# Layer-0 linear attention: values projected per token and K-transpose-V accumulated per head in a single PSUM bank, with the matching weight, bias and finishing code

A Trainium2 kernel in Tile, reviewed for correctness before it was run.

## The reference

~~~python
import numpy as np
import jax
import jax.numpy as jnp
def _softmax(x, axis=-1):
    return jax.nn.softmax(x, axis=axis)
def _gelu(x):
    return jax.nn.gelu(x, approximate=True)
def _silu(x):
    return jax.nn.silu(x)
def _sigmoid(x):
    return jax.nn.sigmoid(x)
def _layernorm(x, axis=-1, eps=1e-5):
    m = jnp.mean(x, axis=axis, keepdims=True)
    v = jnp.var(x, axis=axis, keepdims=True)
    return (x - m) / jnp.sqrt(v + eps)
def _scatter_add(tgt, idx, src, axis=0):
    return tgt.at[idx].add(src)
def _segment_sum(src, seg, n):
    return jax.ops.segment_sum(src, seg, n)
kernel_name = 'mk_conv_preact_d2_conv_nchw384_34d6cf'
def setup_inputs(seed: int = 0):
    np.random.seed(seed)
    _w = jnp.asarray
    def _rec_inputs():
        import jax
        import jax.numpy as jnp
        _gk = jax.random.key(seed)
        x = -0.0004039 + 1 * jax.random.normal(jax.random.fold_in(_gk, 1), (8, 384, 64, 64), jnp.float32)
        return x
    x = _rec_inputs()
    def _L0_conv_setup():
        import jax, jax.numpy as jnp
        import numpy as np
        THETA = 10000.0
        EMBED_DIM = 384
        NUM_HEADS = 6
        def apply_rope_2d(x):
            B, C, H, W = x.shape
            dim = C // 2
            inv = 1.0 / THETA ** (jnp.arange(0, dim, 2, dtype=x.dtype) / dim)
            fh = jnp.arange(H, dtype=x.dtype)[:, None] * inv[None, :]
            fw = jnp.arange(W, dtype=x.dtype)[:, None] * inv[None, :]
            fh_flat = jnp.broadcast_to(fh[:, None, :], (H, W, dim // 2)).reshape(H * W, dim // 2)
            fw_flat = jnp.broadcast_to(fw[None, :, :], (H, W, dim // 2)).reshape(H * W, dim // 2)
            x_seq = x.reshape(B, C, H * W).transpose(0, 2, 1)
            x_h, x_w = (x_seq[..., :dim], x_seq[..., dim:])
            def apply_rotary(t, f):
                cos = jnp.repeat(jnp.cos(f), 2, axis=-1)
                sin = jnp.repeat(jnp.sin(f), 2, axis=-1)
                t1, t2 = jnp.split(t, 2, axis=-1)
                rot = jnp.concatenate([-t2, t1], axis=-1)
                return t * cos + rot * sin
            x_h = apply_rotary(x_h, fh_flat)
            x_w = apply_rotary(x_w, fw_flat)
            x_out = jnp.concatenate([x_h, x_w], axis=-1)
            return x_out.transpose(0, 2, 1).reshape(B, C, H, W)
        def conv1x1(x, W, b):
            return jnp.einsum('oc,bchw->bohw', W, x) + b[None, :, None, None]
        key = jax.random.key(seed)
        ks = jax.random.split(key, 9)
        B, C, H, W = (8, EMBED_DIM, 64, 64)
        s = 1.0 / np.sqrt(C)
        inp = {'x': jax.random.normal(ks[0], (B, C, H, W), dtype=jnp.float32)}
        for i, name in enumerate(['q', 'k', 'v', 'fc']):
            inp[f'W{name}'] = jax.random.uniform(ks[1 + 2 * i], (C, C), dtype=jnp.float32, minval=-s, maxval=s)
            inp[f'b{name}'] = jax.random.uniform(ks[2 + 2 * i], (C,), dtype=jnp.float32, minval=-s, maxval=s)
        return inp
    _L0_conv_all = _L0_conv_setup()
    _L0_conv_in = {k: v for k, v in _L0_conv_all.items() if k in ('Wq', 'bq', 'Wk', 'bk', 'Wv', 'bv', 'Wfc', 'bfc', )}
    del _L0_conv_all
    def _L1_conv_setup():
        import jax, jax.numpy as jnp
        import numpy as np
        B, DIM, H, W = (2, 384, 256, 256)
        HID = DIM * 1
        P = 8
        key = jax.random.key(seed)
        k0, k1, k2, k3, k4 = jax.random.split(key, 5)
        x = jax.random.normal(k0, (B, DIM, H, W), jnp.float32)
        fft_filter = jax.random.normal(k1, (HID, P, P // 2 + 1), jnp.float32)
        w_in = jax.random.normal(k2, (HID, DIM), jnp.float32) * (1.0 / np.sqrt(DIM))
        w_dw = jax.random.normal(k3, (HID, 1, 3, 3), jnp.float32) * (1.0 / 3.0)
        w_out = jax.random.normal(k4, (DIM, HID // 2), jnp.float32) * (1.0 / np.sqrt(HID // 2))
        return {'x': x, 'fft_filter': fft_filter, 'w_in': w_in, 'w_dw': w_dw, 'w_out': w_out}
    _L1_conv_all = _L1_conv_setup()
    _L1_conv_in = {k: v for k, v in _L1_conv_all.items() if k in ('fft_filter', 'w_in', 'w_dw', 'w_out', )}
    del _L1_conv_all
    return {
        "x": x,
        "L0_conv_Wq": _L0_conv_in["Wq"],
        "L0_conv_bq": _L0_conv_in["bq"],
        "L0_conv_Wk": _L0_conv_in["Wk"],
        "L0_conv_bk": _L0_conv_in["bk"],
        "L0_conv_Wv": _L0_conv_in["Wv"],
        "L0_conv_bv": _L0_conv_in["bv"],
        "L0_conv_Wfc": _L0_conv_in["Wfc"],
        "L0_conv_bfc": _L0_conv_in["bfc"],
        "L1_conv_fft_filter": _L1_conv_in["fft_filter"],
        "L1_conv_w_in": _L1_conv_in["w_in"],
        "L1_conv_w_dw": _L1_conv_in["w_dw"],
        "L1_conv_w_out": _L1_conv_in["w_out"],
    }
def reference(x, L0_conv_Wq, L0_conv_bq, L0_conv_Wk, L0_conv_bk, L0_conv_Wv, L0_conv_bv, L0_conv_Wfc, L0_conv_bfc, L1_conv_fft_filter, L1_conv_w_in, L1_conv_w_dw, L1_conv_w_out):
    import jax
    import jax.numpy as jnp
    def _L0_conv_ref(x, Wq, bq, Wk, bk, Wv, bv, Wfc, bfc):
        import jax, jax.numpy as jnp
        import numpy as np
        THETA = 10000.0
        EMBED_DIM = 384
        NUM_HEADS = 6
        def apply_rope_2d(x):
            B, C, H, W = x.shape
            dim = C // 2
            inv = 1.0 / THETA ** (jnp.arange(0, dim, 2, dtype=x.dtype) / dim)
            fh = jnp.arange(H, dtype=x.dtype)[:, None] * inv[None, :]
            fw = jnp.arange(W, dtype=x.dtype)[:, None] * inv[None, :]
            fh_flat = jnp.broadcast_to(fh[:, None, :], (H, W, dim // 2)).reshape(H * W, dim // 2)
            fw_flat = jnp.broadcast_to(fw[None, :, :], (H, W, dim // 2)).reshape(H * W, dim // 2)
            x_seq = x.reshape(B, C, H * W).transpose(0, 2, 1)
            x_h, x_w = (x_seq[..., :dim], x_seq[..., dim:])
            def apply_rotary(t, f):
                cos = jnp.repeat(jnp.cos(f), 2, axis=-1)
                sin = jnp.repeat(jnp.sin(f), 2, axis=-1)
                t1, t2 = jnp.split(t, 2, axis=-1)
                rot = jnp.concatenate([-t2, t1], axis=-1)
                return t * cos + rot * sin
            x_h = apply_rotary(x_h, fh_flat)
            x_w = apply_rotary(x_w, fw_flat)
            x_out = jnp.concatenate([x_h, x_w], axis=-1)
            return x_out.transpose(0, 2, 1).reshape(B, C, H, W)
        def conv1x1(x, W, b):
            return jnp.einsum('oc,bchw->bohw', W, x) + b[None, :, None, None]
        B, C, H, W = x.shape
        nh = NUM_HEADS
        hd = C // nh
        scale = hd ** (-0.5)
        q = apply_rope_2d(conv1x1(x, Wq, bq))
        k = apply_rope_2d(conv1x1(x, Wk, bk))
        v = conv1x1(x, Wv, bv)
        def to_heads(t):
            return t.reshape(B, nh, hd, H * W).transpose(0, 1, 3, 2)
        q = jax.nn.elu(to_heads(q) * scale) + 1.0
        k = jax.nn.elu(to_heads(k)) + 1.0
        v = to_heads(v)
        kv = jnp.einsum('bhnd,bhne->bhde', k, v)
        k_sum = k.sum(axis=2)
        normalizer = jnp.einsum('bhnd,bhd->bhn', q, k_sum)[..., None]
        out = jnp.einsum('bhnd,bhde->bhne', q, kv) / (normalizer + 1e-06)
        out = out.transpose(0, 1, 3, 2).reshape(B, C, H, W)
        return conv1x1(out, Wfc, bfc)
    def _L1_conv_ref(x, fft_filter, w_in, w_dw, w_out):
        import jax, jax.numpy as jnp
        import numpy as np
        B, DIM, H, W = (2, 384, 256, 256)
        HID = DIM * 1
        P = 8
        b, c, h, w = x.shape
        hid = w_in.shape[0]
        hb, wb = (h // P, w // P)
        t = jnp.einsum('bchw,oc->bohw', x, w_in)
        tp = t.reshape(b, hid, hb, P, wb, P)
        tf = jnp.fft.rfft2(tp, axes=(3, 5))
        tf = tf * fft_filter[None, :, None, :, None, :]
        tp = jnp.fft.irfft2(tf, s=(P, P), axes=(3, 5))
        t = tp.reshape(b, hid, h, w)
        t = jax.lax.conv_general_dilated(t, w_dw, window_strides=(1, 1), padding='SAME', feature_group_count=hid, dimension_numbers=('NCHW', 'OIHW', 'NCHW'))
        x1, x2 = (t[:, :hid // 2], t[:, hid // 2:])
        g = jax.nn.gelu(x1, approximate=False) * x2
        return jnp.einsum('bchw,oc->bohw', g, w_out)
    def _gn(v, G=32, eps=1e-5):
        B_, C_, H_, W_ = v.shape
        g = v.reshape(B_, G, C_ // G, H_, W_)
        m = jnp.mean(g, axis=(2, 3, 4), keepdims=True)
        s = jnp.var(g, axis=(2, 3, 4), keepdims=True)
        return ((g - m) / jnp.sqrt(s + eps)).reshape(v.shape)
    def _ln_c(v, eps=1e-6):
        m = jnp.mean(v, axis=1, keepdims=True)
        s = jnp.var(v, axis=1, keepdims=True)
        return (v - m) / jnp.sqrt(s + eps)
    def _ln_t(v, eps=1e-5):
        m = jnp.mean(v, axis=-1, keepdims=True)
        s = jnp.var(v, axis=-1, keepdims=True)
        return (v - m) / jnp.sqrt(s + eps)
    def _to_tokens(v):
        B_, C_, H_, W_ = v.shape
        return v.reshape(B_, C_, H_ * W_).transpose(0, 2, 1)
    def _from_tokens(t, like):
        B_, C_, H_, W_ = like.shape
        return t.transpose(0, 2, 1).reshape(B_, C_, H_, W_)
    x = x + _L0_conv_ref(_gn(x), L0_conv_Wq, L0_conv_bq, L0_conv_Wk, L0_conv_bk, L0_conv_Wv, L0_conv_bv, L0_conv_Wfc, L0_conv_bfc)
    x = x + _L1_conv_ref(_gn(x), L1_conv_fft_filter, L1_conv_w_in, L1_conv_w_dw, L1_conv_w_out)
    return x
_drawn_inputs = setup_inputs
def setup_inputs(seed=0):
    import zlib
    import numpy as np
    out = dict(_drawn_inputs(seed))
    spreads = {}
    factors = {'L0_conv_Wq': 8.0,
     'L0_conv_bq': 200.0,
     'L0_conv_Wk': 8.0,
     'L0_conv_bk': 200.0,
     'L0_conv_Wv': 8.0,
     'L0_conv_bv': 2.791,
     'L0_conv_Wfc': 2.776}
    for name, (base, spread) in spreads.items():
        noise = np.random.default_rng([zlib.crc32(name.encode()), seed]).standard_normal(out[name].shape)
        drawn = base * np.exp(spread * noise) if base else spread * noise
        out[name] = jnp.asarray(drawn.astype(out[name].dtype))
    for name, factor in factors.items():
        out[name] = (out[name] * factor).astype(out[name].dtype)
    return out
~~~

## The kernel before

This version passed the check below.

~~~python
from contextlib import ExitStack
import numpy as np
import concourse.bass as bass
import concourse.tile as tile
from concourse import mybir
from concourse._compat import with_exitstack
F32 = mybir.dt.float32
BF16 = mybir.dt.bfloat16
AF = mybir.ActivationFunctionType
ALU = mybir.AluOpType
P = 128
C = 384
CT = 3
H = W = 64
N = H * W
NBAND = 8
BT = N // NBAND
NH = 6
HD = 64
GROUP = C // 32
QC = 96
QRUNS = ((0, 0, 96), (192, 96, 32), (96, 128, 96), (288, 224, 32), (224, 256, 64), (320, 320, 64))
QPERM = np.concatenate([np.arange(c, c + n) for c, _, n in QRUNS])
VTILES = ((0, 1), (0, 1, 2), (1, 2))
PERM = np.r_[0:128, 192:320, 128:192, 320:384]
def shape_constants():
    f32 = np.float32
    c = {}
    grp = np.arange(C) // GROUP
    c["gmat"] = (grp[:, None] == grp[None, :]).astype(f32) / f32(GROUP)
    dim = C // 2
    inv = (1.0 / np.power(f32(10000.0), np.arange(0, dim, 2, dtype=f32) / f32(dim))).astype(f32)
    ang = (np.arange(H, dtype=f32)[:, None] * inv[None, :]).astype(f32)
    cos, sin = np.cos(ang).astype(f32), np.sin(ang).astype(f32)
    sgn = np.where(np.arange(QC) < QC // 2, -1.0, 1.0).astype(f32)
    ssin = sin * sgn[None, :]
    tok = np.arange(N).reshape(NBAND, 4, P)
    tk = np.stack([np.stack([t[tok // W], t[tok % W]], 3) for t in (cos, ssin)], 1)
    c["tk"] = np.ascontiguousarray(tk.transpose(3, 0, 1, 2, 4, 5))
    half, within = QPERM // (C // 2), QPERM % (C // 2)
    freq = within // 2
    partner_sign = np.where(within < QC, -1.0, 1.0).astype(f32)
    n = np.arange(N)
    pos = np.where(half[:, None] == 0, n[None, :] // W, n[None, :] % W)
    cq = cos[pos, freq[:, None]].reshape(CT, P, NBAND, BT)
    sq = (sin[pos, freq[:, None]] * partner_sign[:, None]).reshape(CT, P, NBAND, BT)
    c["tq"] = np.ascontiguousarray(np.stack([cq[0], sq[0], cq[1], sq[1]], 2))
    c["cq2"] = np.ascontiguousarray(cq[2, :, 0, :W])
    c["sq2"] = np.ascontiguousarray(np.roll(sq[2, :, 0, :W], 64, axis=0))
    e = np.zeros((4, 32, C), f32)
    e[:, QPERM // HD, np.arange(C)] = 1.0
    c["expand"] = e.reshape(P, C)
    c["ident"] = np.eye(P, dtype=f32)
    coefs = []
    for v in range(5):
        for u in range(8):
            if v in (0, 4):
                if u in (0, 4):
                    coefs.append((u, v, 0, 1.0))
                elif u < 4:
                    coefs += [(u, v, 0, 2.0), (u, v, 1, 2.0)]
            else:
                coefs += [(u, v, 0, 2.0), (u, v, 1, 2.0)]
    assert len(coefs) == 64
    pp, qq = np.arange(64) // 8, np.arange(64) % 8
    fwd = np.zeros((64, 64))
    bwd = np.zeros((64, 64))
    fsel = np.zeros((40, 64))
    for k, (u, v, part, a) in enumerate(coefs):
        th = 2 * np.pi * ((u * pp + v * qq) % 8) / 8
        fwd[:, k] = np.sin(th) if part else np.cos(th)
        bwd[k] = fwd[:, k] * a / 64
        if v in (0, 4):
            fsel[u * 5 + v, k] += 0.5
            fsel[(-u % 8) * 5 + v, k] += 0.5
        else:
            fsel[u * 5 + v, k] = 1.0
    two = np.eye(2)
    c["dft"] = np.kron(two, fwd).astype(f32)
    c["idft"] = np.kron(two, bwd).astype(f32)
    c["fsel"] = np.concatenate([fsel, fsel], 1).astype(f32)
    return c
@with_exitstack
def conv_blocks_kernel(ctx: ExitStack, tc: tile.TileContext, a: dict, out: bass.AP, nb: int):
    nc = tc.nc
    const = ctx.enter_context(tc.tile_pool(name="const", bufs=1))
    xp = ctx.enter_context(tc.tile_pool(name="xp", bufs=10))
    work = ctx.enter_context(tc.tile_pool(name="work", bufs=10))
    qp = ctx.enter_context(tc.tile_pool(name="qp", bufs=2))
    small = ctx.enter_context(tc.tile_pool(name="small", bufs=2))
    psum = ctx.enter_context(tc.tile_pool(name="psum", bufs=8, space=bass.MemoryType.PSUM))
    def ps_tile(name):
        return psum.tile([P, 512], F32, tag="ps", name=name)
    def w_tile(shape, name):
        return work.tile(shape, F32, tag="w", name=name)
    x_in = [a["x"][b].rearrange("(t p) n -> p t n", p=P) for b in range(nb)]
    x_out = [out[b].rearrange("(t p) n -> p t n", p=P) for b in range(nb)]
    xt = {}
    def load_x(b, j):
        if b >= nb:
            return
        t = xp.tile([P, CT, BT], F32, tag="x", name=f"x_{b}_{j}")
        nc.sync.dma_start(t, x_in[b][:, :, j * BT : (j + 1) * BT])
        xt[b, j] = t
    stats = {}
    def band_stats(b, j, layer, x_):
        if j == 0:
            stats[b, layer] = small.tile([P, CT, NBAND, 6], F32, tag=f"st{layer}", name=f"st{layer}_{b}")
        for t in range(CT):
            nc.vector.bn_stats(stats[b, layer][:, t, j, :], x_[:, t, :])
    def stream_stats(b, j):
        if b >= nb:
            return
        t = w_tile([P, CT, BT], f"xs_{b}_{j}")
        nc.sync.dma_start(t, x_in[b][:, :, j * BT : (j + 1) * BT])
        band_stats(b, j, 0, t)
    load_x(0, 0)
    def const_tile(shape, name, src):
        t = const.tile(shape, F32, tag=name, name=name)
        nc.scalar.dma_start(t, src)
        return t
    def weight(name):
        return const_tile([P, CT, C], name, a[name].rearrange("(t p) o -> p t o", p=P))
    gmat = const_tile([P, CT, C], "gmat", a["gmat"].rearrange("(t p) o -> p t o", p=P))
    ident = const_tile([P, P], "ident", a["ident"])
    bk_bc = const_tile([P, C], "bk_bc", a["bk"].partition_broadcast(P))
    for j in range(1, NBAND):
        load_x(0, j)
    bv = const_tile([1, C], "bv", a["bv"].unsqueeze(0))
    bq = const.tile([P, CT], F32, tag="bq", name="bq")
    for c0, at, n in QRUNS:
        t, p0, quarter, first = at // P, at % P, c0 // QC, c0 % QC
        nc.scalar.dma_start(bq[p0 : p0 + n, t : t + 1], a["bq"][first : first + n, quarter : quarter + 1])
    cq2 = const_tile([P, W], "cq2", a["cq2"])
    sq2 = const_tile([P, W], "sq2", a["sq2"])
    expand = const_tile([P, C], "expand", a["expand"])
    bfc = const_tile([P, CT], "bfc", a["bfc"])
    w_in = weight("w_in")
    dft = const_tile([P, P], "dft", a["dft"])
    idft = const_tile([P, P], "idft", a["idft"])
    w_dw = const_tile([P, CT, 9], "w_dw", a["w_dw"])
    w_out = const.tile([P, 2, C], F32, tag="w_out", name="w_out")
    nc.gpsimd.memset(w_out[0:64, 1, :], 0.0)
    nc.scalar.dma_start(w_out[:, 0, :], a["w_out"][0:P, :])
    nc.scalar.dma_start(w_out[64:P, 1, :], a["w_out"][P : P + 64, :])
    scale = HD ** -0.5
    bqs = const.tile([P, CT], F32, tag="bqs", name="bqs")
    nc.vector.tensor_scalar_mul(bqs, bq, scale)
    filt = const.tile([P, C], F32, tag="filt", name="filt")
    f_raw = w_tile([40, C], "f_raw")
    nc.scalar.dma_start(f_raw, a["fft_filter"])
    f_sel = w_tile([40, P], "f_sel")
    nc.scalar.dma_start(f_sel, a["fsel"])
    ps = ps_tile("ps_filt")
    nc.tensor.matmul(ps[:, :C], f_sel, f_raw, start=True, stop=True)
    nc.vector.tensor_copy(filt, ps[:, :C])
    eps = const.tile([P, 1], F32, tag="eps", name="eps")
    nc.gpsimd.memset(eps, 1e-5)
    kvt_bd = const.tile([P, CT, C], F32, tag="kvt_bd", name="kvt_bd")
    nc.gpsimd.memset(kvt_bd, 0.0)
    ks_bd = const.tile([P, CT, 32], F32, tag="ks_bd", name="ks_bd")
    nc.gpsimd.memset(ks_bd, 0.0)
    pick = const.tile([QC, P], BF16, tag="pick", name="pick")
    nc.gpsimd.memset(pick, 0.0)
    for s in range(3):
        nc.gpsimd.memset(pick[32 * s : 32 * s + 1, :], 1.0)
    ring = []
    for i in range(2):
        t = const.tile([P, CT, 10, W + 2], F32, tag=f"ring{i}", name=f"ring{i}")
        nc.gpsimd.memset(t, 0.0)
        ring.append(t)
    gated = const.tile([P, 2, BT], F32, tag="gated", name="gated")
    nc.gpsimd.memset(gated[0:64, 1, :], 0.0)
    def norm_params(b, layer):
        st = stats.pop((b, layer))
        n = f"{layer}_{b}"
        mv = small.tile([P, CT, 2], F32, tag="mv", name=f"mv{n}")
        for t in range(CT):
            nc.vector.bn_aggr(mv[:, t, :], st[:, t, :, :].rearrange("p a b -> p (a b)"))
        def group_mean(src, name):
            ps = ps_tile(name)
            for m in range(CT):
                for t in range(CT):
                    nc.tensor.matmul(
                        ps[:, m : m + 1],
                        gmat[:, t, m * P : (m + 1) * P],
                        src[:, t : t + 1],
                        start=(t == 0),
                        stop=(t == CT - 1),
                    )
            return ps[:, 0:CT]
        mean = small.tile([P, CT], F32, tag="mean", name=f"mean{n}")
        nc.vector.tensor_copy(mean, mv[:, :, 0])
        gm = small.tile([P, CT], F32, tag="gm", name=f"gm{n}")
        nc.vector.tensor_copy(gm, group_mean(mean, f"ps_m{n}"))
        d = small.tile([P, CT], F32, tag="d", name=f"d{n}")
        nc.vector.tensor_sub(d, mean, gm)
        nc.vector.tensor_mul(d, d, d)
        nc.vector.tensor_add(d, d, mv[:, :, 1])
        var = small.tile([P, CT], F32, tag="var", name=f"var{n}")
        nc.vector.tensor_scalar_add(var, group_mean(d, f"ps_v{n}"), eps)
        sd = small.tile([P, CT], F32, tag="sd", name=f"sd{n}")
        nc.scalar.activation(sd, var, AF.Sqrt)
        rs = small.tile([P, CT], F32, tag=f"rs{layer}", name=f"rs{n}")
        nc.vector.reciprocal(rs, sd)
        y = small.tile([P, CT], F32, tag="y", name=f"y{n}")
        nc.vector.tensor_mul(y, rs, rs)
        nc.vector.tensor_mul(y, y, var)
        nc.vector.tensor_scalar(y, y, -0.5, 1.5, ALU.mult, ALU.add)
        nc.vector.tensor_mul(rs, rs, y)
        minus_mean = small.tile([P, CT], F32, tag=f"mm{layer}", name=f"mm{n}")
        nc.vector.tensor_scalar_mul(minus_mean, gm, -1.0)
        nb_ = small.tile([P, CT], F32, tag=f"nb{layer}", name=f"nb{n}")
        nc.vector.tensor_mul(nb_, minus_mean, rs)
        return rs, nb_, minus_mean
    def normalised(b, j, params, order, name):
        rs, nb_, _ = params
        h = w_tile([P, CT, BT], f"h{name}_{b}_{j}")
        for t in range(CT):
            dst, src = h[:, t, :], xt[b, j][:, t, :]
            if order is not None:
                blocks, width = order
                dst = dst.rearrange("p (b r c) -> p r b c", b=blocks, r=8, c=width)
                src = src.rearrange("p (r b c) -> p r b c", b=blocks, r=8, c=width)
            nc.scalar.activation(dst, src, AF.Identity, bias=nb_[:, t : t + 1], scale=rs[:, t : t + 1])
        return h
    def elu_plus_one(x_, e):
        nc.scalar.activation(e, x_, AF.Relu, scale=-1.0)
        nc.scalar.activation(e, e, AF.Exp, scale=-1.0)
        nc.vector.scalar_tensor_tensor(x_, x_, 0.0, e, ALU.max, ALU.add)
    w_in_dram = {n: a[n].rearrange("(t p) o -> p t o", p=P) for n in ("wk", "wq", "wv", "wfc")}
    def load_weight(b, name, runs):
        if b >= nb:
            return None
        if name in ("wk", "wq"):
            t = small.tile([P, CT, C], F32, tag=name, name=f"{name}_{b}", bufs=1)
        else:
            t = w_tile([P, CT, C], f"{name}_{b}")
        for c0, at, n in runs:
            nc.sync.dma_start(t[:, :, at : at + n], w_in_dram[name][:, :, c0 : c0 + n])
        return t
    def scale_weight(w, params, factor=1.0):
        for i in range(CT):
            nc.vector.tensor_scalar(w[:, i, :], w[:, i, :], params[0][:, i : i + 1], factor, ALU.mult, ALU.mult)
    def k_bias(b, params, wk):
        minus_mean = params[2]
        p_ = ps_tile(f"pbk_{b}")
        for t in range(CT):
            nc.tensor.matmul(
                p_[:, :C],
                minus_mean[:, t : t + 1].to_broadcast([P, P]),
                wk[:, t, :],
                start=(t == 0),
                stop=(t == CT - 1),
            )
        parts = small.tile([QC, C], BF16, tag="kbias", name=f"kbias_{b}")
        rest = small.tile([QC, C], F32, tag="krest", name=f"krest_{b}", bufs=1)
        nc.vector.tensor_add(rest, p_[:QC, :C], bk_bc[:QC, :])
        nc.vector.tensor_copy(parts, rest)
        second, third = slice(32, 64), slice(64, QC)
        nc.vector.tensor_sub(rest, rest, parts)
        nc.vector.tensor_copy(parts[second, :], rest[second, :])
        nc.vector.tensor_copy(parts[third, :], rest[third, :])
        nc.vector.tensor_sub(rest[third, :], rest[third, :], parts[third, :])
        nc.vector.tensor_copy(parts[third, :], rest[third, :])
        return parts
    def q_bias(b, params, wq):
        minus_mean = params[2]
        p_ = ps_tile(f"pbq_{b}")
        for m in range(CT):
            for t in range(CT):
                nc.tensor.matmul(
                    p_[:, m : m + 1],
                    wq[:, t, m * P : (m + 1) * P],
                    minus_mean[:, t : t + 1],
                    start=(t == 0),
                    stop=(t == CT - 1),
                )
        t = small.tile([P, CT], F32, tag="qbias", name=f"qbias_{b}")
        nc.vector.tensor_add(t, p_[:, :CT], bqs)
        return t
    def v_bias(b, params, wv):
        nb_ = params[1]
        p_ = ps_tile(f"pbv_{b}")
        for t in range(CT):
            nc.tensor.matmul(
                p_[:1, :C], nb_[:, t : t + 1], wv[:, t, :], start=(t == 0), stop=(t == CT - 1)
            )
        t = small.tile([1, C], F32, tag="vbias", name=f"vbias_{b}", bufs=1)
        nc.vector.tensor_add(t, p_[:1, :C], bv)
        return t
    def k_project(b, j, wks, bias):
        tk = qp.tile([P, 2, 4, 2, QC], F32, tag="turn", name=f"tk_{b}_{j}")
        nc.sync.dma_start(tk, a["tk"][:, j])
        xk = w_tile([P, 4, C + 1], f"xk_{b}_{j}")
        nc.gpsimd.memset(xk[:, :, C : C + 1], 1.0)
        kc = w_tile([P, 4, C], f"kc_{b}_{j}")
        ks = w_tile([P, 4, C], f"ks_{b}_{j}")
        half = C // 2
        for i in range(4):
            def tokens(t):
                return xt[b, j][:, t, i * P : (i + 1) * P]
            pk, px = ps_tile(f"pk_{b}_{j}_{i}"), ps_tile(f"px_{b}_{j}_{i}")
            nc.tensor.matmul(pk[:, :C], pick, bias, start=True, stop=False)
            for t in range(CT):
                nc.tensor.matmul(pk[:, :C], tokens(t), wks[:, t, :], start=False, stop=(t == CT - 1))
            for t in range(CT):
                nc.tensor.transpose(px[:, t * P : (t + 1) * P], tokens(t), ident)
            nc.scalar.copy(xk[:, i, :C], px[:, :C])
            def chans(t, c0, c1):
                return t.rearrange("p (g c) -> p g c", g=2)[:, :, c0:c1].rearrange(
                    "p g (f two) -> p g f two", two=2
                )
            def table(t, f0, f1):
                return tk[:, t, i, :, f0:f1].unsqueeze(3).to_broadcast([P, 2, f1 - f0, 2])
            nc.vector.tensor_mul(chans(kc[:, i, :], 0, half), chans(pk[:, :C], 0, half), table(0, 0, QC))
            nc.vector.tensor_mul(chans(ks[:, i, :], 0, QC), chans(pk[:, :C], QC, half), table(1, 0, QC // 2))
            nc.vector.tensor_mul(chans(ks[:, i, :], QC, half), chans(pk[:, :C], 0, QC), table(1, QC // 2, QC))
        nc.vector.tensor_add(kc, kc, ks)
        elu_plus_one(kc, ks)
        return kc, xk
    def kx_accumulate(b, j, kf, xk, acc):
        for i in range(4):
            for m in range(CT):
                nc.tensor.matmul(
                    acc[m][:, : C + 1],
                    kf[:, i, m * P : (m + 1) * P],
                    xk[:, i, :],
                    start=(j == 0 and i == 0),
                    stop=(j == NBAND - 1 and i == 3),
                )
    def kv_finish(b, acc, params, vb, wv, wfc):
        rs = params[0]
        kx = w_tile([P, CT, C + 1], f"kx_{b}")
        for m in range(CT):
            if m == 1:
                nc.vector.tensor_copy(kx[:, m, :], acc[m][:, : C + 1])
            else:
                nc.scalar.copy(kx[:, m, :], acc[m][:, : C + 1])
        row = small.tile([1, C], F32, tag="ksrow", name=f"ksrow_{b}", bufs=1)
        pr = ps_tile(f"pr_{b}")
        for m in range(CT):
            nc.tensor.matmul(
                pr[:1, m * P : (m + 1) * P], kx[:, m, C : C + 1], ident, start=True, stop=True
            )
        nc.scalar.copy(row, pr[:1, :C])
        for c0, at, n in QRUNS:
            for s in range(0, n, 32):
                h, c, q = (c0 + s) // HD, c0 + s, at + s
                nc.gpsimd.tensor_copy(
                    ks_bd[q % P : q % P + 32, q // P, h : h + 1], kx[c % P : c % P + 32, c // P, C : C + 1]
                )
        xks = w_tile([P, CT, C], f"xks_{b}")
        for t in range(CT):
            pt = ps_tile(f"pt_{b}_{t}")
            for m in range(CT):
                nc.tensor.transpose(pt[:, m * P : (m + 1) * P], kx[:, m, t * P : (t + 1) * P], ident)
            nc.scalar.activation(xks[:, t, :], pt[:, :C], AF.Copy, scale=rs[:, t : t + 1])
        pv = ps_tile(f"pv_{b}")
        for m in range(CT):
            mm = slice(m * P, (m + 1) * P)
            nc.tensor.matmul(pv[:, mm], vb[:, mm], row[:, mm], start=True, stop=False)
            for t in range(CT):
                nc.tensor.matmul(pv[:, mm], wv[:, t, mm], xks[:, t, mm], start=False, stop=(t == CT - 1))
        for c0, at, n in QRUNS:
            s = 0
            while s < n:
                c = c0 + s
                h = c // HD
                k = min(n - s, (h + 1) * HD - c)
                p0 = (h % 2) * HD
                nc.vector.tensor_copy(
                    kvt_bd[p0 : p0 + HD, h // 2, at + s : at + s + k], pv[p0 : p0 + HD, c : c + k]
                )
                s += k
        mt = small.tile([P, CT, C], F32, tag="mt", name=f"mt_{b}", bufs=1)
        for t in range(CT):
            pm = ps_tile(f"pm_{b}_{t}")
            for v in VTILES[t]:
                nc.tensor.matmul(
                    pm[:, :C],
                    kvt_bd[:, v, t * P : (t + 1) * P],
                    wfc[:, v, :],
                    start=(v == VTILES[t][0]),
                    stop=(v == VTILES[t][-1]),
                )
            nc.scalar.copy(mt[:, t, :], pm[:, :C])
        return mt
    def q_project(b, j, wqs, bias):
        tq = qp.tile([P, 4, BT], F32, tag="turn", name=f"tq_{b}_{j}")
        nc.sync.dma_start(tq, a["tq"][:, j])
        pq = []
        for m in range(CT):
            p_ = ps_tile(f"pq_{b}_{j}_{m}")
            for t in range(CT):
                nc.tensor.matmul(
                    p_,
                    wqs[:, t, m * P : (m + 1) * P],
                    xt[b, j][:, t, :],
                    start=(t == 0),
                    stop=(t == CT - 1),
                )
            pq.append(p_)
        qc = w_tile([P, CT, BT], f"qc_{b}_{j}")
        qs = w_tile([P, CT, BT], f"qs_{b}_{j}")
        def turn(dst, src, m, table):
            nc.vector.scalar_tensor_tensor(dst, src, m, table, ALU.add, ALU.mult)
        for m in range(2):
            turn(qc[:, m, :], pq[m], bias[:, m : m + 1], tq[:, 2 * m, :])
            turn(qs[:, 1 - m, :], pq[m], bias[:, m : m + 1], tq[:, 3 - 2 * m, :])
        def by_row(ap):
            return ap.rearrange("p (r w) -> p r w", w=W)
        def columns(ap, n):
            return ap.unsqueeze(1).to_broadcast([n, 8, W])
        turn(by_row(qc[:, 2, :]), by_row(pq[2]), bias[:, 2:3], columns(cq2, P))
        for to, of in ((slice(0, 64), slice(64, P)), (slice(64, P), slice(0, 64))):
            turn(by_row(qs[to, 2, :]), by_row(pq[2][of, :]), bias[of, 2:3], columns(sq2[of, :], 64))
        nc.vector.tensor_add(qc, qc, qs)
        elu_plus_one(qc, qs)
        return qc
    def q_normalise(b, j, q):
        pn = ps_tile(f"pn_{b}_{j}")
        for t in range(CT):
            for s in range(4):
                nc.tensor.matmul(
                    pn[32 * s : 32 * s + 32, :P],
                    ks_bd[:, t, :],
                    q[:, t, s * P : (s + 1) * P],
                    start=(t == 0),
                    stop=(t == CT - 1),
                )
        rn = small.tile([P, P], F32, tag="rn", name=f"rn_{b}_{j}")
        nc.vector.tensor_scalar_add(rn, pn[:, :P], 1e-6)
        nc.vector.reciprocal(rn, rn)
        return rn
    def q_spread(b, j, q, rn):
        for two in range(2):
            pr = [ps_tile(f"prb_{b}_{j}_{two}_{i}") for i in range(2)]
            for t in range(CT):
                for i in range(2):
                    strip = slice(32 * (2 * two + i), 32 * (2 * two + i) + 32)
                    nc.tensor.matmul(
                        pr[i][:, t * P : (t + 1) * P],
                        expand[strip, t * P : (t + 1) * P],
                        rn[strip, :],
                        start=True,
                        stop=True,
                    )
            for i in range(2):
                qq = q[:, :, (2 * two + i) * P : (2 * two + i + 1) * P]
                nc.vector.tensor_mul(qq, qq, pr[i][:, :C].rearrange("p (t n) -> p t n", t=CT))
    def project_out(b, j, q, mt):
        for m in range(CT):
            p_ = ps_tile(f"pf_{b}_{j}_{m}")
            for t in range(CT):
                nc.tensor.matmul(
                    p_, mt[:, t, m * P : (m + 1) * P], q[:, t, :], start=(t == 0), stop=(t == CT - 1)
                )
            xm = xt[b, j][:, m, :]
            nc.vector.scalar_tensor_tensor(xm, p_, bfc[:, m : m + 1], xm, ALU.add, ALU.add)
        band_stats(b, j, 1, xt[b, j])
    def expand_filter(b, j, params):
        h = normalised(b, j, params, (8, 8), "f")
        ht = w_tile([P, 4, C], f"ht_{b}_{j}")
        tf = w_tile([P, 4, C], f"tf_{b}_{j}")
        for i in range(4):
            p_ = ps_tile(f"pi_{b}_{j}_{i}")
            for t in range(CT):
                nc.tensor.matmul(
                    p_[:, :C],
                    h[:, t, i * P : (i + 1) * P],
                    w_in[:, t, :],
                    start=(t == 0),
                    stop=(t == CT - 1),
                )
            nc.scalar.copy(ht[:, i, :], p_[:, :C])
        for i in range(4):
            p_ = ps_tile(f"pd_{b}_{j}_{i}")
            nc.tensor.matmul(p_[:, :C], dft, ht[:, i, :], start=True, stop=True)
            nc.vector.tensor_mul(tf[:, i, :], p_[:, :C], filt)
        return tf
    def back_transform(b, j, tf):
        t = ring[j % 2]
        for m in range(CT):
            p_ = ps_tile(f"pb_{b}_{j}_{m}")
            for i in range(4):
                nc.tensor.matmul(
                    p_[:, i * P : (i + 1) * P],
                    tf[:, i, m * P : (m + 1) * P],
                    idft,
                    start=True,
                    stop=True,
                )
            nc.scalar.copy(
                t[:, m, 1:9, 1 : W + 1].rearrange("p r (b c) -> p r b c", c=8),
                p_.rearrange("p (b r c) -> p r b c", b=8, r=8),
            )
        if j == 0:
            nc.gpsimd.memset(t[:, :, 0, :], 0.0)
        else:
            before = ring[(j - 1) % 2]
            nc.gpsimd.tensor_copy(t[:, :, 0, :], before[:, :, 8, :])
            nc.gpsimd.tensor_copy(before[:, :, 9, :], t[:, :, 1, :])
        if j == NBAND - 1:
            nc.gpsimd.memset(t[:, :, 9, :], 0.0)
    def depthwise_gate(b, j):
        t = ring[j % 2]
        acc = w_tile([P, CT, 8, W], f"dw_{b}_{j}")
        for m in range(CT):
            for k in range(9):
                src = t[:, m, k // 3 : k // 3 + 8, k % 3 : k % 3 + W]
                wd = w_dw[:, m, k : k + 1]
                if k == 0:
                    nc.scalar.activation(acc[:, m], src, AF.Copy, scale=wd)
                else:
                    nc.vector.scalar_tensor_tensor(acc[:, m], src, wd, acc[:, m], ALU.mult, ALU.add)
        g = gated
        af = acc.rearrange("p t r w -> p t (r w)")
        nc.scalar.activation(g[:, 0, :], af[:, 0, :], AF.Gelu)
        nc.scalar.activation(g[64:P, 1, :], af[0:64, 2, :], AF.Gelu)
        nc.vector.tensor_mul(g[:, 0, :], g[:, 0, :], af[:, 1, :])
        nc.vector.tensor_mul(g[64:P, 1, :], g[64:P, 1, :], af[64:P, 2, :])
    def contract(b, j):
        g = gated
        x_ = xt.pop((b, j))
        for m in range(CT):
            p_ = ps_tile(f"pw_{b}_{j}_{m}")
            for s in range(2):
                nc.tensor.matmul(
                    p_, w_out[:, s, m * P : (m + 1) * P], g[:, s, :], start=(s == 0), stop=(s == 1)
                )
            nc.vector.tensor_add(x_[:, m, :], p_, x_[:, m, :])
        nc.sync.dma_start(x_out[b][:, :, j * BT : (j + 1) * BT], x_)
    k_runs = ((0, 0, C),)
    def layer0_params(b):
        if b >= nb:
            return None
        params = norm_params(b, 0)
        wk = load_weight(b, "wk", k_runs)
        scale_weight(wk, params)
        return params, wk, k_bias(b, params, wk)
    class Keys:
        def __init__(self, b, prepared):
            self.b, self.live = b, b < nb
            if self.live:
                self.params, self.wk, self.bias = prepared
                self.kf = {}
        def project(self, j):
            if self.live and j < NBAND:
                self.kf[j] = k_project(self.b, j, self.wk, self.bias)
        def accumulate(self, j):
            if self.live and 0 <= j < NBAND:
                if j == 0:
                    self.acc = [ps_tile(f"acc_{self.b}_{m}") for m in range(CT)]
                kx_accumulate(self.b, j, *self.kf.pop(j), self.acc)
        def prepare(self, j):
            if self.live and j == 4:
                self.wq = load_weight(self.b, "wq", QRUNS)
                scale_weight(self.wq, self.params, scale)
                self.qbias = q_bias(self.b, self.params, self.wq)
            if self.live and j == NBAND:
                self.wv, self.wfc = (load_weight(self.b, n, k_runs) for n in ("wv", "wfc"))
                self.vbias = v_bias(self.b, self.params, self.wv)
    def queries(b, keys):
        params, wq, qbias, wv, wfc, vbias = keys.params, keys.wq, keys.qbias, keys.wv, keys.wfc, keys.vbias
        q = {j: q_project(b, j, wq, qbias) for j in range(2)}
        mt = kv_finish(b, keys.acc, params, vbias, wv, wfc)
        prepared = None
        for j in range(NBAND + 1):
            if j < NBAND:
                rn = q_normalise(b, j, q[j])
            if j + 2 < NBAND:
                q[j + 2] = q_project(b, j + 2, wq, qbias)
            if j < NBAND:
                q_spread(b, j, q[j], rn)
            if j >= 1:
                project_out(b, j - 1, q.pop(j - 1), mt)
            if j == 2:
                prepared = layer0_params(b + 1)
            if j in (4, 5):
                load_x(b + 1, j - 4)
        return prepared
    for j in range(NBAND):
        band_stats(0, j, 0, xt[0, j])
    keys = Keys(0, layer0_params(0))
    for j in range(NBAND + 1):
        keys.project(j)
        keys.accumulate(j - 1)
        keys.prepare(j)
        if j < NBAND:
            stream_stats(1, j)
    for b in range(nb):
        prepared = queries(b, keys)
        keys = Keys(b + 1, prepared)
        params = norm_params(b, 1)
        keys.project(0)
        for j in range(NBAND + 2):
            if j < NBAND:
                tf = expand_filter(b, j, params)
            if j >= 2:
                contract(b, j - 2)
                if j < NBAND:
                    load_x(b + 1, j)
            if j < NBAND:
                back_transform(b, j, tf)
            if j >= 2:
                keys.project(j - 1)
            keys.accumulate(j - 2)
            keys.prepare(j)
            if 1 <= j <= NBAND:
                depthwise_gate(b, j - 1)
            if j < NBAND:
                stream_stats(b + 2, j)
def kernel(**inputs):
    import concourse.bacc as bacc
    from concourse.bass_utils import run_bass_kernel_spmd
    g = {k: np.asarray(v) for k, v in inputs.items()}
    B = g["x"].shape[0]
    def by_tile(v, p):
        return v.reshape(-1, p).T
    arrays = {
        "x": g["x"].reshape(B, C, N),
        "wq": g["L0_conv_Wq"].T,
        "wk": g["L0_conv_Wk"].T,
        "wv": g["L0_conv_Wv"].T,
        "wfc": g["L0_conv_Wfc"].T,
        "bq": by_tile(g["L0_conv_bq"], QC),
        "bk": g["L0_conv_bk"],
        "bv": g["L0_conv_bv"],
        "bfc": by_tile(g["L0_conv_bfc"], P),
        "fft_filter": g["L1_conv_fft_filter"].reshape(C, 40)[PERM].T,
        "w_in": g["L1_conv_w_in"][PERM].T,
        "w_dw": g["L1_conv_w_dw"].reshape(C, 9)[PERM].reshape(CT, P, 9).transpose(1, 0, 2),
        "w_out": g["L1_conv_w_out"].T,
        **shape_constants(),
    }
    arrays = {f"in_{k}": np.ascontiguousarray(v) for k, v in arrays.items()}
    nc = bacc.Bacc("TRN2", target_bir_lowering=False, num_devices=1)
    args = {
        k[3:]: nc.dram_tensor(k, v.shape, mybir.dt.from_np(v.dtype), kind="ExternalInput").ap()
        for k, v in arrays.items()
    }
    out = nc.dram_tensor("out_dram", (B, C, N), F32, kind="ExternalOutput").ap()
    with tile.TileContext(nc) as tc:
        conv_blocks_kernel(tc, args, out, B)
    r = run_bass_kernel_spmd(nc, [arrays], core_ids=[0])
    return r.results[0]["out_dram"].reshape(B, C, H, W)
~~~

## The change

The earlier version accumulated K-transpose-x over all 384 channels in three PSUM banks and applied the value weights afterwards. This version projects the values per token with norm-scaled `wv` and accumulates only the six 64x64 head blocks, plus a ones column for the key sum, in one bank. A zero matmul opens the accumulation for each partition half, and every head then adds into its own columns. The value bias enters at the end as a rank-one term, key sum times bias, and three transposes produce the layout that `kvt_bd` needs.

~~~diff
--- before.py
+++ after.py
@@ -125,9 +125,9 @@
     ident = const_tile([P, P], "ident", a["ident"])
     bk_bc = const_tile([P, C], "bk_bc", a["bk"].partition_broadcast(P))
     for j in range(1, NBAND):
         load_x(0, j)
-    bv = const_tile([1, C], "bv", a["bv"].unsqueeze(0))
+    bv_bc = const_tile([P, C], "bv_bc", a["bv"].partition_broadcast(P))
     bq = const.tile([P, CT], F32, tag="bq", name="bq")
     for c0, at, n in QRUNS:
         t, p0, quarter, first = at // P, at % P, c0 // QC, c0 % QC
         nc.scalar.dma_start(bq[p0 : p0 + n, t : t + 1], a["bq"][first : first + n, quarter : quarter + 1])
@@ -163,8 +163,10 @@
     pick = const.tile([QC, P], BF16, tag="pick", name="pick")
     nc.gpsimd.memset(pick, 0.0)
     for s in range(3):
         nc.gpsimd.memset(pick[32 * s : 32 * s + 1, :], 1.0)
+    zeros = const.tile([1, CT, HD + 1], BF16, tag="zeros", name="zeros")
+    nc.gpsimd.memset(zeros, 0.0)
     ring = []
     for i in range(2):
         t = const.tile([P, CT, 10, W + 2], F32, tag=f"ring{i}", name=f"ring{i}")
         nc.gpsimd.memset(t, 0.0)
@@ -231,9 +233,9 @@
     w_in_dram = {n: a[n].rearrange("(t p) o -> p t o", p=P) for n in ("wk", "wq", "wv", "wfc")}
     def load_weight(b, name, runs):
         if b >= nb:
             return None
-        if name in ("wk", "wq"):
+        if name != "wfc":
             t = small.tile([P, CT, C], F32, tag=name, name=f"{name}_{b}", bufs=1)
         else:
             t = w_tile([P, CT, C], f"{name}_{b}")
         for c0, at, n in runs:
@@ -252,10 +254,10 @@
                 wk[:, t, :],
                 start=(t == 0),
                 stop=(t == CT - 1),
             )
-        parts = small.tile([QC, C], BF16, tag="kbias", name=f"kbias_{b}")
-        rest = small.tile([QC, C], F32, tag="krest", name=f"krest_{b}", bufs=1)
+        parts = small.tile([QC, C], BF16, tag="kbias", name=f"kbias_{b}", bufs=1)
+        rest = w_tile([QC, C], f"krest_{b}")
         nc.vector.tensor_add(rest, p_[:QC, :C], bk_bc[:QC, :])
         nc.vector.tensor_copy(parts, rest)
         second, third = slice(32, 64), slice(64, QC)
         nc.vector.tensor_sub(rest, rest, parts)
@@ -279,35 +281,43 @@
         t = small.tile([P, CT], F32, tag="qbias", name=f"qbias_{b}")
         nc.vector.tensor_add(t, p_[:, :CT], bqs)
         return t
     def v_bias(b, params, wv):
-        nb_ = params[1]
+        minus_mean = params[2]
         p_ = ps_tile(f"pbv_{b}")
         for t in range(CT):
             nc.tensor.matmul(
-                p_[:1, :C], nb_[:, t : t + 1], wv[:, t, :], start=(t == 0), stop=(t == CT - 1)
+                p_[:, :C],
+                minus_mean[:, t : t + 1].to_broadcast([P, P]),
+                wv[:, t, :],
+                start=(t == 0),
+                stop=(t == CT - 1),
             )
-        t = small.tile([1, C], F32, tag="vbias", name=f"vbias_{b}", bufs=1)
-        nc.vector.tensor_add(t, p_[:1, :C], bv)
+        t = small.tile([P, CT, HD], F32, tag="vbias", name=f"vbias_{b}", bufs=1)
+        for h in range(2):
+            part = slice(h * HD, (h + 1) * HD)
+            def heads(ap):
+                return ap[part, :C].rearrange("p (m two d) -> p m two d", m=CT, two=2)[:, :, h, :]
+            nc.vector.tensor_add(t[part], heads(p_), heads(bv_bc))
         return t
-    def k_project(b, j, wks, bias):
+    def kv_project(b, j, wk, wv, bias):
         tk = qp.tile([P, 2, 4, 2, QC], F32, tag="turn", name=f"tk_{b}_{j}")
         nc.sync.dma_start(tk, a["tk"][:, j])
-        xk = w_tile([P, 4, C + 1], f"xk_{b}_{j}")
-        nc.gpsimd.memset(xk[:, :, C : C + 1], 1.0)
+        v = w_tile([P, 4, NH, HD + 1], f"v_{b}_{j}")
+        nc.gpsimd.memset(v[:, :, :, HD : HD + 1], 1.0)
         kc = w_tile([P, 4, C], f"kc_{b}_{j}")
         ks = w_tile([P, 4, C], f"ks_{b}_{j}")
         half = C // 2
         for i in range(4):
             def tokens(t):
                 return xt[b, j][:, t, i * P : (i + 1) * P]
-            pk, px = ps_tile(f"pk_{b}_{j}_{i}"), ps_tile(f"px_{b}_{j}_{i}")
+            pk, pv = ps_tile(f"pk_{b}_{j}_{i}"), ps_tile(f"pv_{b}_{j}_{i}")
             nc.tensor.matmul(pk[:, :C], pick, bias, start=True, stop=False)
             for t in range(CT):
-                nc.tensor.matmul(pk[:, :C], tokens(t), wks[:, t, :], start=False, stop=(t == CT - 1))
+                nc.tensor.matmul(pk[:, :C], tokens(t), wk[:, t, :], start=False, stop=(t == CT - 1))
             for t in range(CT):
-                nc.tensor.transpose(px[:, t * P : (t + 1) * P], tokens(t), ident)
-            nc.scalar.copy(xk[:, i, :C], px[:, :C])
+                nc.tensor.matmul(pv[:, :C], tokens(t), wv[:, t, :], start=(t == 0), stop=(t == CT - 1))
+            nc.scalar.copy(v[:, i, :, :HD], pv[:, :C].rearrange("p (h d) -> p h d", h=NH))
             def chans(t, c0, c1):
                 return t.rearrange("p (g c) -> p g c", g=2)[:, :, c0:c1].rearrange(
                     "p g (f two) -> p g f two", two=2
                 )
@@ -317,61 +327,48 @@
             nc.vector.tensor_mul(chans(ks[:, i, :], 0, QC), chans(pk[:, :C], QC, half), table(1, 0, QC // 2))
             nc.vector.tensor_mul(chans(ks[:, i, :], QC, half), chans(pk[:, :C], 0, QC), table(1, QC // 2, QC))
         nc.vector.tensor_add(kc, kc, ks)
         elu_plus_one(kc, ks)
-        return kc, xk
-    def kx_accumulate(b, j, kf, xk, acc):
+        return kc, v
+    def kv_accumulate(b, j, kf, v, acc):
+        if j == 0:
+            for h in range(2):
+                nc.tensor.matmul(acc[h * HD : (h + 1) * HD], pick[0:1, :HD], zeros, start=True, stop=False)
         for i in range(4):
-            for m in range(CT):
-                nc.tensor.matmul(
-                    acc[m][:, : C + 1],
-                    kf[:, i, m * P : (m + 1) * P],
-                    xk[:, i, :],
-                    start=(j == 0 and i == 0),
-                    stop=(j == NBAND - 1 and i == 3),
-                )
-    def kv_finish(b, acc, params, vb, wv, wfc):
-        rs = params[0]
-        kx = w_tile([P, CT, C + 1], f"kx_{b}")
-        for m in range(CT):
-            if m == 1:
-                nc.vector.tensor_copy(kx[:, m, :], acc[m][:, : C + 1])
-            else:
-                nc.scalar.copy(kx[:, m, :], acc[m][:, : C + 1])
-        row = small.tile([1, C], F32, tag="ksrow", name=f"ksrow_{b}", bufs=1)
-        pr = ps_tile(f"pr_{b}")
-        for m in range(CT):
-            nc.tensor.matmul(
-                pr[:1, m * P : (m + 1) * P], kx[:, m, C : C + 1], ident, start=True, stop=True
+            for h in range(NH):
+                nc.tensor.matmul(
+                    acc[(h % 2) * HD : (h % 2 + 1) * HD, h // 2, :],
+                    kf[:, i, h * HD : (h + 1) * HD],
+                    v[:, i, h, :],
+                    start=False,
+                    stop=(j == NBAND - 1 and i == 3 and h >= NH - 2),
+                )
+    def kv_finish(b, acc, vb, wfc):
+        ksum = small.tile([P, CT], F32, tag="ksum", name=f"ksum_{b}")
+        nc.vector.tensor_copy(ksum, acc[:, :, HD])
+        kx = small.tile([P, CT, HD], F32, tag="kx", name=f"kx_{b}", bufs=1)
+        for m in range(CT):
+            nc.vector.scalar_tensor_tensor(
+                kx[:, m, :], vb[:, m, :], ksum[:, m : m + 1], acc[:, m, :HD], ALU.mult, ALU.add
             )
-        nc.scalar.copy(row, pr[:1, :C])
         for c0, at, n in QRUNS:
             for s in range(0, n, 32):
                 h, c, q = (c0 + s) // HD, c0 + s, at + s
                 nc.gpsimd.tensor_copy(
-                    ks_bd[q % P : q % P + 32, q // P, h : h + 1], kx[c % P : c % P + 32, c // P, C : C + 1]
-                )
-        xks = w_tile([P, CT, C], f"xks_{b}")
-        for t in range(CT):
-            pt = ps_tile(f"pt_{b}_{t}")
-            for m in range(CT):
-                nc.tensor.transpose(pt[:, m * P : (m + 1) * P], kx[:, m, t * P : (t + 1) * P], ident)
-            nc.scalar.activation(xks[:, t, :], pt[:, :C], AF.Copy, scale=rs[:, t : t + 1])
-        pv = ps_tile(f"pv_{b}")
-        for m in range(CT):
-            mm = slice(m * P, (m + 1) * P)
-            nc.tensor.matmul(pv[:, mm], vb[:, mm], row[:, mm], start=True, stop=False)
-            for t in range(CT):
-                nc.tensor.matmul(pv[:, mm], wv[:, t, mm], xks[:, t, mm], start=False, stop=(t == CT - 1))
+                    ks_bd[q % P : q % P + 32, q // P, h : h + 1], ksum[c % P : c % P + 32, c // P : c // P + 1]
+                )
+        pt = ps_tile(f"pt_{b}")
+        for m in range(CT):
+            nc.tensor.transpose(pt[:HD, m * P : (m + 1) * P], kx[:, m, :], ident)
         for c0, at, n in QRUNS:
             s = 0
             while s < n:
                 c = c0 + s
                 h = c // HD
                 k = min(n - s, (h + 1) * HD - c)
                 p0 = (h % 2) * HD
                 nc.vector.tensor_copy(
-                    kvt_bd[p0 : p0 + HD, h // 2, at + s : at + s + k], pv[p0 : p0 + HD, c : c + k]
+                    kvt_bd[p0 : p0 + HD, h // 2, at + s : at + s + k], pt[:HD, c : c + k]
                 )
                 s += k
         mt = small.tile([P, CT, C], F32, tag="mt", name=f"mt_{b}", bufs=1)
         for t in range(CT):
@@ -535,37 +532,40 @@
     def layer0_params(b):
         if b >= nb:
             return None
         params = norm_params(b, 0)
-        wk = load_weight(b, "wk", k_runs)
+        wk, wv = (load_weight(b, n, k_runs) for n in ("wk", "wv"))
         scale_weight(wk, params)
-        return params, wk, k_bias(b, params, wk)
+        bias = k_bias(b, params, wk)
+        scale_weight(wv, params)
+        return params, wk, wv, bias
     class Keys:
         def __init__(self, b, prepared):
             self.b, self.live = b, b < nb
             if self.live:
-                self.params, self.wk, self.bias = prepared
+                self.params, self.wk, self.wv, self.bias = prepared
                 self.kf = {}
         def project(self, j):
             if self.live and j < NBAND:
-                self.kf[j] = k_project(self.b, j, self.wk, self.bias)
+                self.kf[j] = kv_project(self.b, j, self.wk, self.wv, self.bias)
         def accumulate(self, j):
             if self.live and 0 <= j < NBAND:
                 if j == 0:
-                    self.acc = [ps_tile(f"acc_{self.b}_{m}") for m in range(CT)]
-                kx_accumulate(self.b, j, *self.kf.pop(j), self.acc)
+                    bank = ps_tile(f"acc_{self.b}")
+                    self.acc = bank[:, : CT * (HD + 1)].rearrange("p (m d) -> p m d", m=CT)
+                kv_accumulate(self.b, j, *self.kf.pop(j), self.acc)
         def prepare(self, j):
             if self.live and j == 4:
                 self.wq = load_weight(self.b, "wq", QRUNS)
                 scale_weight(self.wq, self.params, scale)
                 self.qbias = q_bias(self.b, self.params, self.wq)
             if self.live and j == NBAND:
-                self.wv, self.wfc = (load_weight(self.b, n, k_runs) for n in ("wv", "wfc"))
+                self.wfc = load_weight(self.b, "wfc", k_runs)
                 self.vbias = v_bias(self.b, self.params, self.wv)
     def queries(b, keys):
-        params, wq, qbias, wv, wfc, vbias = keys.params, keys.wq, keys.qbias, keys.wv, keys.wfc, keys.vbias
+        wq, qbias, wfc, vbias = keys.wq, keys.qbias, keys.wfc, keys.vbias
         q = {j: q_project(b, j, wq, qbias) for j in range(2)}
-        mt = kv_finish(b, keys.acc, params, vbias, wv, wfc)
+        mt = kv_finish(b, keys.acc, vbias, wfc)
         prepared = None
         for j in range(NBAND + 1):
             if j < NBAND:
                 rn = q_normalise(b, j, q[j])
~~~

## The check

The check is the build for the chip, then a run in the instruction-level simulator with its race detector on. The run must end, and the outputs must be finite and agree with the reference within bounds. The ways it can end:

A. it passes
B. a data race: two accesses to the same memory (SBUF, PSUM or DRAM) that nothing orders, a PSUM bank conflict among them
C. a semaphore race: a wait that different increments can meet, or an increment or clear that is not ordered with a wait and can change what the wait sees
D. deadlock or hang: instructions wait on each other for ever, whether the build finds the cycle, the simulator stops, or the run times out
E. NaN or inf turns up in an output or on the way
F. wrong values: finite, but they differ from the reference by more than the check allows
G. a read of memory that was never written or still holds another tile's data, or an access out of bounds
H. the build refuses the kernel: no space, an operand or instruction that the hardware rules do not allow, or a check of the builder such as low-precision accumulation
I. the chip stops the program with an error

## The review, before the run

**PSUM accumulation (highest risk).** Six head groups share one bank: even heads on partitions 0-63, odd heads on 64-127, and columns `h // 2` of 65 each, 195 in all.
- If each head set `start`, it would clear its neighbours' written-bits. The Trainium skill's PSUM page says `first_mm` clears the whole bank over the written quadrants.
- The code avoids this. `pick[0:1, :HD]` against `zeros` runs with `start=True` once per half, writing [64, 3, 65], so every bit of the 195 columns is set with data 0. The second opener touches only quadrants 2 and 3.
- All 8x4x6 head matmuls use `start=False` and add.
- `stop` is set on heads 4 and 5 at `j == 7, i == 3`, the last write to each half. This closes a group counted by zero region. A checker that counts groups by exact output range would object, so this pattern deserves the least trust.
- `ps_tile` is 512 fp32, a full bank, so nothing else shares it.

**Matmul shapes.** K=1 and K=128 with M=64 at output partitions 0 and 64 are legal column positions. Mixing a bf16 opener with fp32 accumulation already occurs with `pick` and `bias`. A 65-column moving operand is no odder than the former 385.

**Layout.**
- `acc[p, m, e]` holds head 2m + p//64 and key channel m*128 + p.
- `vbias[half h, m, d]` picks head 2m + h through `heads`, so `scalar_tensor_tensor` computes vb*ksum + acc, which is the sum of k(v+vb).
- It has one PSUM input only.
- The transpose gives `pt[e, m*128+p]`, so column c is the key channel.
- Copies from `pt[:HD, c:c+k]` to partitions `p0` shift 0 to 64 for odd heads. Existing DVE code does the same in `q_project`.
- `ksum[c % P, c // P]` matches the former ones column for `ks_bd`. It sits in SBUF, so GpSimd may read it.

**Bias numerics.** `v_bias` uses `minus_mean` on `wv` already multiplied by `rs`. This equals the old `nb_` with raw `wv`. `scale_weight(wv, params)` precedes every use. All of it is fp32, with no new cancellation.

**Single-buffer tiles.**
- `wv`, `wk` and `kbias` for b+1 are first written in `queries(b)` at `j == 2`. The last readers for b, `kv_project(b, 7)` and `v_bias(b)`, are emitted before `queries(b)`.
- `vbias` b+1 is written after `kv_finish(b)`.
- `kx` and `mt` are local to the block.

**Work slots (10).**
- The initial phase peaks at 5: v and kc of one band, then v, kc and ks of the next.
- `queries` peaks at about 5: four `qc` plus one `qs`. At its start it holds `wfc` and the first two bands.
- `krest` joins briefly at `j == 2`.
- The old `kx`, `xks` and `wv` no longer take slots.
- Program order never needs more than 10, so there is no cycle.

**PSUM slots (8).** The long-lived accumulator falls from three banks to one.

**SBUF space, per partition with 32-byte padding.**

| Pool | Bytes |
|---|---|
| const | about 46,368 |
| xp | 61,440 |
| work, 10 x 6,240 | 62,400 |
| qp | 16,384 |
| small | about 25,024 |
| **total** | **about 211,616** |

- The Trainium skill's SBUF page gives about 208 KiB, 212,992 bytes. It fits with roughly 1.3 KiB spare.
- Moving `krest` to `work` and cutting `kbias` to one buffer pay for `wv`.
- This is the second doubtful place.

**Uninitialised reads.**
- `v` gets its ones by `memset` on `HD : HD + 1` and the rest by `scalar.copy`.
- `vbias` is written in both halves.
- `pt` is read only on rows 0-63, columns 0-383, all written.
- `zeros` and `bv_bc` are fully filled.
- Layer 0's `nb_` is now written and never read, which is harmless.

**Ordering.** There are no hand-written semaphores. Every cross-engine edge goes through tiles that the framework tracks. `kv_accumulate(7)` runs at `j == 8` in the first phase and `j == 9` afterwards, always before `kv_finish`.

Chances: A 81%, B 2%, C 1%, D 3%, E 1%, F 4%, G 2%, H 5%, I 1%.
Forecast: A.

## The result

The version passed the check. It also gave the right result on a Trainium2 chip.

## Why

The version passed the check and was right on the chip, so each risky place held. No run with a part left out is shown. The slips below are worked out from code and skill pages, and none was run.

**One bank, six accumulations.** Heads 0, 2, 4 share partitions 0-63 of the bank and heads 1, 3, 5 share 64-127, each pair in its own 65 columns.
- Only the opener uses `start=True`: `nc.tensor.matmul(acc[h * HD : (h + 1) * HD], pick[0:1, :HD], zeros, start=True, stop=False)`. It writes 0 to 195 columns of one half and sets their written-bits. Every head matmul then has `start=False` and adds.
- The second opener writes only the upper two quadrants, so it cannot clear the first half's bits. The Trainium skill's PSUM page gives the clearing range as the bank times the quadrants written.
- The slip would be to keep the old `start=(j == 0 and i == 0)` per head. Heads 2 and 4 would clear head 0's bits, and its matmul at `i == 1` would overwrite the sum from `i == 0`. On the chip, heads 0 to 3 would each lose 128 of 4096 tokens, with finite but wrong numbers.

**Value bias.** The normalised value is `wv` scaled by `rs`, applied to x, plus a per-channel constant.
- The constant now comes from `minus_mean` against the scaled `wv`. The old one came from `nb_`, already multiplied by `rs`, against the raw `wv`. Both give minus mean times `rs` times weight.
- Changing only the weight and keeping `params[1]` would have applied `rs` twice.
- `scale_weight(wv, params)` stands in `layer0_params`, ahead of every `kv_project` and of `v_bias`.
- The ones column gives `ksum`. The `scalar_tensor_tensor` in `kv_finish` adds `vb` times `ksum` to `acc`, with `acc` as its only PSUM input.

**Layout into `kvt_bd`.** `heads` picks head 2m + h on half h, which is where `acc` keeps it. The transpose turns the 128 key channels of pair m into columns, so the copies read `pt[:HD, c : c + k]` with c the plain channel number. The old source began at `p0`. Left so, odd heads would have read rows 64-127 of `pt`, which nothing writes.

**Single buffers.** `wk`, `wv` and `kbias` of the next batch are first written from `queries` at `j == 2`. Their last readers for the current batch, `kv_project` of band 7 and `v_bias`, come earlier in the code. The framework's tracking of the tiles supplies the waits.

**Slots in `work`.** In the main loop the fullest point is `keys.project(j - 1)`. There `v` and `kc` of band j-2 wait for `accumulate`, and `v`, `kc`, `ks` of band j-1 are made: five of ten.

**SBUF space.** The count is 211,616 bytes per partition against about 212,992, leaving 1,376. `krest` back in `small` would cost 1,536 and exceed that. `kbias` with two buffers would cost 768 and still fit.

**Not settled.** The allocator's real total is not printed, so the margin is a count by hand. No run shows whether the opener was needed: `start=True` on the first head of each half alone would also follow the skill's rule.

## On a chip

The run on the chip gave the right result, so nothing remains open about correctness for that run. A simulator pass alone would leave open whether its written-bit rule matches silicon for heads sharing a quadrant; the PSUM skill page states the rule as measured on trn2, and the chip result agrees with it. Speed was not shown.

## The review in hindsight

The forecast was right. The deciding step was the written-bit trace: "every bit of the 195 columns is set with data 0. The second opener touches only quadrants 2 and 3." Together with `start=False` on every head matmul, that closes the place where a `start=True` on each head would silently lose sums on the chip.

The bias check was also sound: "This equals the old `nb_` with raw `wv`" compares both changed factors instead of one.

The SBUF table correctly picked space as a close call, and it credits the moves of `krest` and `kbias` with paying for `wv`. By its own numbers only the `krest` move is needed.

One gap is real. "Program order never needs more than 10" rested on the first phase and `queries`. The main loop, where `h`, `ht`, `tf`, the key tiles and `dw` take turns, was not counted. The count there peaks at five, so the conclusion stands.

The worry about `stop` on heads 4 and 5 was left as a possibility. The pass shows that the check accepts the pattern.

## What to carry to other kernels

When several accumulations move into one PSUM bank, list every `start=True` with the quadrants and columns it writes, and ask whose written-bits it clears while their sums are open. When a scale moves from an activation into a weight, check each bias built from that weight, since both factors must change together. When a buffer is added to a nearly full SBUF, add up all pools per partition, and for each tile cut to one buffer find the last reader before the next first write.
